# A change to a kernel

A Trainium2 kernel in raw Bass. Each change is traced through the code before it is run; then its result is given, and at the end why.

## The inputs

From the reference program:

~~~python
kernel_name = 'mk_recurrent_d2_jaxref_r4_5c9c62'
~~~

The reference program's inputs, by name, type and shape:

~~~text
L0_attn_x: float32 [8, 512, 256]
L0_attn_W_in: float32 [256, 64]
L0_attn_b_in: float32 [64]
L0_attn_W_gate: float32 [256, 256]
L0_attn_b_gate: float32 [256]
L0_attn_A: float32 [64, 64]
L0_attn_Bm: float32 [64, 64]
L0_attn_C: float32 [256, 64]
L0_attn_D: float32 [256, 64]
L0_attn_W_out: float32 [256, 256]
L0_attn_b_out: float32 [256]
L0_ffn_wf: float32 [256, 256]
L0_ffn_uf: float32 [256, 256]
L0_ffn_bf: float32 [256]
L0_ffn_wi: float32 [256, 256]
L0_ffn_ui: float32 [256, 256]
L0_ffn_bi: float32 [256]
L0_ffn_wc: float32 [256, 256]
L0_ffn_uc: float32 [256, 256]
L0_ffn_bc: float32 [256]
L0_ffn_wo: float32 [256, 256]
L0_ffn_uo: float32 [256, 256]
L0_ffn_bo: float32 [256]
L0_ffn_in_c: float32 [256]
L1_attn_W_key: float32 [256, 256]
L1_attn_W_query: float32 [256, 256]
L1_attn_W_value: float32 [256, 256]
L1_attn_W_proj: float32 [256, 256]
L1_ffn_prototypes: float32 [32, 256]
L1_ffn_B: float32 [32, 16, 256]
L1_ffn_A: float32 [32, 256, 16]
L1_ffn_bias: float32 [32, 256]
L1_ffn_temp: float32 []
~~~

## The kernel

This version passes the check below. Parts that the changes do not touch are left out, as marked.

~~~python
from contextlib import ExitStack
import concourse.bass as bass
from concourse import mybir
F32 = mybir.dt.float32
BF16 = mybir.dt.bfloat16
U32 = mybir.dt.uint32
ALU = mybir.AluOpType
ACT = mybir.ActivationFunctionType
AX = mybir.AxisListType
B, T, D = 8, 512, 256
ST = 64
P = 128
KT = D // P
NT = T // P
H, HD = 16, 16
NP, RANK = 32, 16
NR = NP * RANK
HALF = T // 2
STEPS = T // B // 2
EPS = 1e-5
SPLIT = 3
PAIRS = [(0, 0), (0, 1), (0, 2), (1, 0), (1, 1), (2, 0)]
BLOCKS = [(0, 3), (3, 2), (5, 1)]
KS = len(PAIRS) * HD
KM = KS + 2
SCORE_SCALE = float(D) ** -1.0 * float(HD) ** -0.5
# ... lines 27 to 29 left out
G = 4
GH = H // G
# ... lines 32 to 34 left out
TQ = 5 * GH // 2
# ... lines 36 to 41 left out
    def __init__(self, handle, per, step=1, credit=1):
        self.sem, self.per, self.step, self.credit = handle, per, step, credit
    def at(self, it, n):
        return it * (self.per * self.step) + (n * self.step + self.credit)
def two_layers(nc, a, out):
    ctx = ExitStack()
    with ctx:
        def sb(name, shape, dt=F32):
            return ctx.enter_context(nc.sbuf_tensor(name, shape, dt))
        def sem(name):
            return ctx.enter_context(nc.semaphore(name))
        def count(name, per, credit=1):
            return Count(sem(name), per, credit=credit)
        def dcount(name, per):
            return Count(sem(name), per, step=16, credit=16)
        xt_d = nc.dram_tensor("xt_d", (B, P, KT, T), F32, kind="Internal").ap()
        st_d = nc.dram_tensor("st_d", (B, P, 2, NT), F32, kind="Internal").ap()
        gt_d = nc.dram_tensor("gt_d", (B, P, KT, T), F32, kind="Internal").ap()
        wx_d = nc.dram_tensor("wx_d", (B, P, NT, D), F32, kind="Internal").ap()
        x1_d = nc.dram_tensor("x1_d", (B, P, NT, D), F32, kind="Internal").ap()
        qk_d = nc.dram_tensor("qk_d", (SPLIT, 2, HD, H, T), BF16, kind="Internal").ap()
        HU = sb("HU", [P, B, T])
        w_cd = sb("w_cd", [P, D])
        w_out = sb("w_out", [P, KT, D])
        w_qk = sb("w_qk", [P, 2, KT, D])
        w_v = sb("w_v", [P, KT, D])
# ... lines 68 to 87 left out
        Q6 = sb("Q6", [P, H, T], BF16)
        K6 = sb("K6", [P, H, T], BF16)
        XT = sb("XT", [P, KT, T])
        GT = sb("GT", [P, KT, T])
# ... lines 92 to 94 left out
        YS = sb("YS", [P, KT, T])
        SG = sb("SG", [P, NT, D])
        S1 = sb("S1", [P, NT, D])
        XT1 = sb("XT1", [P, KT, T])
        QF = sb("QF", [P, 2 * KT, T])
        QB = sb("QB", [P, SPLIT, 2 * KT, T], BF16)
        OS = sb("OS", [P, T])
# ... lines 102 to 113 left out
        dst = sb("dst", [P, NT, NP])
# ... lines 115 to 123 left out
        nm = sb("nm", [P, G, GH, NT])
        nmh = sb("nmh", [GH * NT, G, P], BF16)
        nml = sb("nml", [GH * NT, G, P], BF16)
        AT = sb("AT", [P, NT, D])
        rec = sb("rec", [P, NT, NT])
        ARENA = 2 * 4 * PW + NR // P * T + T + NT * H * 32
# ... lines 130 to 154 left out
        CT = part(KT, T)
        c0 = part(KT)
        TG = part(3, KT, HALF)
        GS = part(KT, HALF)
# ... lines 159 to 164 left out
        HMT = part(NR // P, T)
        HM = part(T)
        VA = part(NT, H, 32)
        R1 = YS[:, :, :].rearrange("p a b -> p (a b)").rearrange("p (t o) -> p t o", t=NT)
        bo = OS[:, 0:D]
        AO = QF[:, 0:KT, :]
# ... lines 171 to 173 left out
        ld_b = sem("ld_b")
# ... lines 175 to 179 left out
        a_x = [dcount(f"a_x{s}", 1) for s in range(2)]
# ... lines 181 to 183 left out
        a_xn = count("a_xn", 2)
        a_tr = count("a_tr", 2 * KT)
        a_xt = count("a_xt", 2 * KT)
        a_u = count("a_u", 2)
        a_ue = count("a_ue", 2)
        a_sx = [dcount(f"a_sx{s}", 1) for s in range(2)]
        a_ss = [dcount(f"a_ss{s}", 1) for s in range(2)]
        c_x = [dcount(f"c_x{n}", 1) for n in range(2)]
        c_u = [count(f"c_u{n}", 1) for n in range(2)]
        c_mm = count("c_mm", 2 * STEPS)
        c_h = count("c_h", 2 * STEPS)
        c_z = count("c_z", 2 * 5)
        c_t = count("c_t", 2 * 8, 7)
        c_w = count("c_w", 2)
        c_c = count("c_c", 2 * 4, 5)
        c_hs = [count(f"c_hs{n}", n + 1) for n in range(2)]
# ... lines 200 to 205 stand in the diff
        f_set = sem("f_set")
        l_xt, l_gt, l_wx, l_x, l_st = (dcount(n, 1) for n in ("l_xt", "l_gt", "l_wx", "l_x", "l_st"))
        x_n = count("x_n", NT)
        y_mm = count("y_mm", KT)
        y_v = count("y_v", KT)
        y_p = count("y_p", 2)
        g_h = count("g_h", 1)
        p_xn = count("p_xn", 1)
        p_hq = count("p_hq", 1)
        g_t = count("g_t", 3)
        p_sg = count("p_sg", 1)
        s_mm = count("s_mm", 2)
        s_v = count("s_v", 2)
        s_p = count("s_p", 2)
        n_st = count("n_st", 2 * NT)
        n_rs = count("n_rs", 2)
        n_mr = count("n_mr", 2)
        n_xn = count("n_xn", NT)
        n_x2 = count("n_x2", NT)
        n_tr = count("n_tr", KT)
        n_xt = count("n_xt", KT)
        q_mm = count("q_mm", 4)
        q_e = count("q_e", 4)
# ... lines 229 to 235 stand in the diff
        v_mm = count("v_mm", 2)
        v_e = count("v_e", 2)
        d_mm = count("d_mm", 1)
        d_v = count("d_v", 14)
        d_p = count("d_p", 1)
        d_e = count("d_e", 1)
        d_m = count("d_m", 2 * NT)
        m_mm = count("m_mm", G * SU)
        m_r = count("m_r", G * SU)
        m_t = count("m_t", G)
        m_a = count("m_a", G)
        m_h = count("m_h", G)
        m_ld = [dcount(f"m_ld{n}", 2) for n in range(G)]
        h_mm = count("h_mm", NT)
        h_v = count("h_v", NT)
        h_t = count("h_t", NT)
        h_e = count("h_e", NT)
        w_t = count("w_t", 1)
        w_e = count("w_e", NT)
# ... lines 255 to 267 left out
        z_v = count("z_v", 2 * 2, 7)
        z_o = dcount("z_o", 1)
        x_v = a["L0_attn_x"].rearrange("b (j p) d -> b p j d", p=P)
        o_view = out.rearrange("b (j p) d -> b p j d", p=P)
        def rows(w):
            return w.rearrange("(k p) n -> p k n", p=P)
        loads_in = [
            (w_in, rows(a["W_in"])), (b_in[ST:P, :], a["b_in"].rearrange("(p o) -> p o", o=1)),
        ]
        loads = [
            (w_ab[0:ST, 0:ST], a["A"]), (w_ab[ST:P, 0:ST], a["Bm"]),
            (b_z[:, 0], a["bf"]), (b_z[:, 1], a["bi"]), (b_z[:, 2], a["bc"]),
            (b_z[:, 3], a["b_gate"]), (c0, a["in_c"]),
            (w_x[:, 0], rows(a["wfT"])), (w_x[:, 1], rows(a["wiT"])), (w_x[:, 2], rows(a["wcT"])),
            (w_c[:, 0], rows(a["ufT"])), (w_c[:, 1], rows(a["uiT"])), (w_c[:, 2], rows(a["ucT"])),
            (w_gate, rows(a["W_gate"])), (w_wo, rows(a["woT"])),
            (w_pt[:, :, :], rows(a["protoT"])), (ntemp[:, :], a["temp"].partition_broadcast(P)),
        ]
# ... lines 286 to 292 stand in the diff
        ]
        block = ctx.enter_context(nc.Block())
        @block.sync
        def _(sp):
            for s in (*a_x, *a_sx, *a_ss, *c_x, c_gs, c_ws, l_xt, l_gt, l_wx, l_x, l_st, q_st, x_sv,
                      x_ld, *q_ld, *m_ld, z_o):
                sp.sem_inc(s.sem, s.credit)
            def load_input(g, s):
                sp.dma_start(xin[s][:, :, :], x_v[bass.ds(g * 2 + s, 1)].rearrange("o p j d -> p (o j) d")
                             ).then_inc(a_x[s].sem, 16)
            def prepass(g, more):
                for s in range(2):
                    sp.wait_ge(a_xn.sem, a_xn.at(g, s + 1))
                    if more:
                        load_input(g + 1, s)
# ... lines 308 to 316 left out
            for dst, src in loads_in:
                sp.dma_start(dst, src).then_inc(ld_in, 16)
            for dst, src in loads:
                sp.dma_start(dst, src).then_inc(ld_w, 16)
# ... lines 321 to 338 left out
            for dst, src in loads_b:
                sp.dma_start(dst, src).then_inc(ld_b, 16)
# ... lines 341 to 347 left out
            def hold():
                sp.sem_inc(carried, 1)
            def load_gates(b):
                one = bass.ds(b, 1)
                sp.wait_ge(y_p.sem, y_p.at(b, 0))
                hold()
                sp.wait_ge(p_sg.sem, p_sg.at(b, 0))
                hold()
                sp.wait_ge(x_n.sem, x_n.at(b, 0))
                sp.dma_start(XT[:, :, :], xt_d[one].rearrange("o p k t -> p (o k) t")).then_inc(l_xt.sem, 16)
                sp.dma_start(GT[:, :, :], gt_d[one].rearrange("o p k t -> p (o k) t")).then_inc(l_gt.sem, 16)
                sp.dma_start(WX[:, :, :], wx_d[one].rearrange("o p j d -> p (o j) d")).then_inc(l_wx.sem, 16)
                sp.dma_start(stb[:, :, :], st_d[one].rearrange("o p c j -> p (o c) j")).then_inc(l_st.sem, 16)
            def load_rows(b):
                sp.wait_ge(x_sv.sem, x_sv.at(b, 0))
                hold()
                sp.wait_ge(n_xn.sem, n_xn.at(b, 0))
                sp.dma_start(X1[:, :, :], x_v[bass.ds(b, 1)].rearrange("o p j d -> p (o j) d")).then_inc(l_x.sem, 16)
            def save_x1(b):
                sp.wait_ge(s_p.sem, s_p.at(b, 2))
                sp.dma_start(x1_d[bass.ds(b, 1)].rearrange("o p j d -> p (o j) d"), X1[:, :, :]
                             ).then_inc(x_sv.sem, 16)
            def load_x1(b, after):
                if after:
                    sp.wait_ge(s_mm.sem, s_mm.at(b + 2, 2))
                    hold()
                sp.wait_ge(x_sv.sem, x_sv.at(b, 1))
                sp.dma_start(R1, x1_d[bass.ds(b, 1)].rearrange("o p j d -> p (o j) d")).then_inc(x_ld.sem, 16)
            def save_operands(b, n):
                if n == 0:
# ... lines 378 to 389 stand in the diff
                    hold()
                heads = slice(g * GH, (g + 1) * GH)
# ... lines 392 to 419 stand in the diff
                if more:
                    save_operands(b + 1, 1)
# ... lines 422 to 432 stand in the diff
            load_rows(0)
            save_half(B - 1, 0)
            save_half(B - 1, 1)
# ... lines 436 to 448 stand in the diff
                stage2(b, True)
                stage3(b, True)
                stage0(b + 1, True)
            stage1(B - 2, True, False)
            stage2(B - 2, True)
            stage3(B - 2, True)
            stage0(B - 1, False)
            stage1(B - 1, False, False)
            stage2(B - 1, False)
            load_x1(B - 1, False)
            sp.wait_ge(z_o.sem, 16 * (B + 1))
        @block.gpsimd
        def _(pool):
            g_ = nc.gpsimd
            for s in (a_rs, a_mr, n_mr, y_p, s_p, p_xn, p_hq, p_sg, n_rs, q_r, d_p, *c_u, *c_hs):
# ... lines 464 to 531 left out
            g_.memset(VA[:, :, :, HD:HD + 1], 1.0).then_inc(f_set, 1)
# ... lines 533 to 565 left out
            def remainder(b, n):
                pool.wait_ge(q_s.sem, q_s.at(b, 2 if n == 0 else 5))
                g_.tensor_tensor(QF[:, KT:], QF[:, KT:], QB[:, n, KT:], ALU.subtract).then_inc(q_r.sem, 1)
# ... lines 569 to 593 left out
            pool.wait_ge(ld_b, 16 * len(loads_b))
# ... lines 595 to 616 left out
        def _(pe):
# ... lines 618 to 640 left out
            def half(b, n):
                work = []
                for z in range(3):
                    for m in range(KT):
                        o = PS[:, z, m * HALF:(m + 1) * HALF]
                        w = slice(m * P, (m + 1) * P)
                        for k in range(KT):
                            work.append((o, w_x[:, z, k, w], XB[:, n, k], k == 0, False, None, z, m))
                        for k in range(KT):
                            work.append((o, w_c[:, z, k, w], CT[:, k, n * HALF:(n + 1) * HALF], False,
                                         k == KT - 1, c_z if m == k == 1 else None, z, m))
                for m in range(KT):
                    for k in range(KT):
                        work.append((PS[:, 3, m * HALF:(m + 1) * HALF], w_gate[:, k, m * P:(m + 1) * P],
                                     XB[:, n, k], k == 0, k == 1, c_z if m == k == 1 else None, 3, m))
                for j in range(2):
                    for k in range(KT):
                        work.append((PS[:, 4, j * D:(j + 1) * D], XB[:, n, k, j * P:(j + 1) * P], w_wo[:, k],
# ... lines 659 to 662 left out
                for s, (o, lhs, rhs, first, last, done, z, m) in enumerate(work):
# ... lines 664 to 667 left out
                    if m == 0 and first:
                        if z < 3:
                            pe.wait_ge(c_t.sem, c_t.at(b, 8 * n - 8 + 2 * z + 2))
                        elif z == 3:
# ... lines 672 to 674 left out
                    if z == 0 and m == 0 and not first and s == KT:
                        pe.wait_ge(c_c.sem, c_c.at(b, 4 * n - 4))
                    mm = pe.matmul(o, lhs, rhs, start=first, stop=last)
# ... lines 678 to 691 left out
            pe.wait_ge(ld_b, 16 * len(loads_b))
# ... lines 693 to 709 left out
            def leave(b, n):
                if n == 0:
                    pe.wait_ge(w_e.sem, w_e.at(b, 0))
# ... lines 713 to 719 left out
            def normal_turn(b):
                pe.wait_ge(z_v.sem, z_v.at(b - 1, -2))
# ... lines 722 to 727 left out
            def query_key(b, n):
                if n == 0:
                    pe.wait_ge(n_xt.sem, n_xt.at(b, KT))
                elif n > 1:
                    pe.wait_ge(q_e.sem, q_e.at(b, n - 1))
                for k in range(KT):
                    mm = pe.matmul(PS[:, 6 + n % 2, :], w_qk[:, n // 2, k, n % 2 * P:(n % 2 + 1) * P],
# ... lines 735 to 739 left out
                    for k in range(KT):
                        mm = pe.matmul(PS[:, 6, j * NP:(j + 1) * NP], XT1[:, k, j * P:(j + 1) * P],
                                       w_pt[:, k], start=(k == 0), stop=(k == KT - 1))
                mm.then_inc(d_mm.sem, 1)
            def value(b, p, more):
                if more:
                    pe.wait_ge(s_v.sem, s_v.at(b + 1, p + 1))
                elif p == 0:
                    pe.wait_ge(w_e.sem, w_e.at(b, NT))
                for j in (2 * p, 2 * p + 1):
                    for k in range(KT):
                        mm = pe.matmul(tokens(6, j), XT1[:, k, j * P:(j + 1) * P], w_v[:, k],
                                       start=(k == 0), stop=(k == KT - 1))
                mm.then_inc(v_mm.sem, 1)
            def low_rank(b, j, more):
                if j:
# ... lines 756 to 762 stand in the diff
                                   start=(k == 0), stop=(k == KT - 1))
                mm.then_inc(h_mm.sem, 1)
            def low_rank_turn(b, j, more):
                if j:
                    pe.wait_ge(h_e.sem, h_e.at(b, j))
                elif more:
                    pe.wait_ge(y_v.sem, y_v.at(b + 1, 2))
                pe.wait_ge(h_v.sem, h_v.at(b, j + 1))
                for n in range(NR // P):
                    mm = pe.transpose(PS[:, 7, n * P:(n + 1) * P], HM[:, n * P:(n + 1) * P], ident[:, :])
                mm.then_inc(h_t.sem, 1)
            def weights_turn(b):
                pe.wait_ge(h_v.sem, h_v.at(b, NT))
                pe.transpose(PS[:, 6, 0:P], wm[:, :, :].rearrange("p j n -> p (j n)"), ident[:, :]
                             ).then_inc(w_t.sem, 1)
            def experts(b, n, more):
                if n == 0:
                    pe.wait_ge(h_e.sem, h_e.at(b, NT))
                    pe.wait_ge(w_e.sem, w_e.at(b, NT))
# ... lines 782 to 793 left out
            def scores(b, g, u):
                i, h, n = ROWS[u]
                bank = u % 3
                if u == 0:
                    pe.wait_ge(q_ld[g].sem, q_ld[g].at(b, 2 * len(BLOCKS)))
                elif u == 2:
                    pe.wait_ge(m_h.sem, m_h.at(b, g))
                elif u > 2:
                    pe.wait_ge(m_r.sem, m_r.at(b, g * SU + u - 2))
                w = (i + 1) * P
                for e in range(n):
                    pe.matmul(PS[:, bank, e * w:(e + 1) * w], Q6[0:KS, g * GH + h + e, i * P:(i + 1) * P],
                              K6[0:KS, g * GH + h + e, 0:w], start=True, stop=False)
# ... lines 807 to 809 left out
            def maxima_turn(b, g):
                pe.wait_ge(m_r.sem, m_r.at(b, (g + 1) * SU))
                pe.transpose(PS[0:GH * NT, SU % 3, 0:P], nm[:, g].rearrange("p h i -> p (h i)"), ident[:, :]
                             ).then_inc(m_t.sem, 1)
            def turned_tile(b, h, kt, bank, at):
                w = T - kt * P
                pe.matmul(PS[:, bank, at:at + w], K6[0:KM, h, kt * P:(kt + 1) * P],
                          Q6[0:KM, h, kt * P:T], start=True, stop=False)
                return pe.matmul(PS[:, bank, at:at + P], identb[:, :], negmask_t[:, :],
                                 start=False, stop=True)
            def turned(b, g, k):
                if k == 0:
                    pe.wait_ge(m_ld[g].sem, m_ld[g].at(b, 2))
                pe.wait_ge(t_e.sem, t_e.at(b, g * TQ + k - 1))
                h, bank = g * GH + k // 5 * 2 + k % 5 // 2, 3 + k % 2
# ... lines 825 to 827 left out
                elif k % 5 % 2 == 0:
# ... lines 829 to 833 left out
            def values(b, g):
# ... lines 835 to 838 left out
                for kt in range(NT):
                    for j in range(GH):
                        w = T - kt * P
                        at = P_AT[kt]
                        mm = pe.matmul(PS[32 * j:32 * j + 32, 5, kt * P:T], VA[:, kt, GH * g + j],
# ... lines 844 to 871 left out
            def stage(b, g, side, nxt):
                for k in range(TQ):
                    turned(b, g, k)
                    if nxt is not None:
# ... lines 876 to 881 left out
            def stage0(b, more, first=False):
                side = {n: [] for n in range(TQ)}
                if more:
                    side[0].append(lambda: leave(b + 1, 0))
                    side[1].append(lambda: leave(b + 1, 1))
                if not first:
                    side[1].append(lambda: values(b - 1, 3))
                    side[3].append(lambda: values_turn(b - 1, 3))
                    side[6].append(lambda: heads_turn(b - 1, True))
                    side[8].append(lambda: project(b - 1, 0))
                    side[9].append(lambda: project(b - 1, 1))
                side[3].append(lambda: value(b, 0, more))
                side[4].append(lambda: value(b, 1, more))
                stage(b, 0, side, (b, 1))
            def stage1(b, more):
                side = {1: [lambda: values(b, 0)], 3: [lambda: values_turn(b, 0)]}
                if more:
                    side[1].append(lambda: normal_turn(b + 1))
                    for n in range(4):
                        side.setdefault(3 + n, []).append(lambda n=n: query_key(b + 1, n))
                    side[8] = [lambda: distance(b + 1)]
                stage(b, 1, side, (b, 2))
            def stage2(b, more):
                side = {0: [], 1: [lambda: values(b, 1)], 2: [], 3: [lambda: values_turn(b, 1)]}
                for n, k in enumerate((0, 2, 3, 4, 5, 6, 7, 8)):
                    side.setdefault(k, []).append(lambda n=n: experts(b, n, more))
                stage(b, 2, side, (b, 3))
            def stage3(b, more, more2):
                side = {1: [lambda: values(b, 2)], 3: [lambda: values_turn(b, 2)]}
                if more2:
                    side.setdefault(1, []).append(lambda: mix(b + 2, 0, True))
                    side.setdefault(2, []).append(lambda: mix(b + 2, 1, True))
                if more:
                    for j in range(NT):
                        side.setdefault(3 + j, []).append(lambda j=j: low_rank(b + 1, j, more2))
                        side.setdefault(4 + j, []).append(lambda j=j: low_rank_turn(b + 1, j, more2))
                    side[8] = [lambda: weights_turn(b + 1)]
                    for j in range(1, NT):
                        side[3 + j].reverse()
                stage(b, 3, side, (b + 1, 0) if more else None)
            for m in range(KT):
                mix(0, m, False)
# ... lines 924 to 929 stand in the diff
            pe.wait_ge(f_e, 2)
            pe.wait_ge(f_p2, 1)
# ... lines 932 to 943 stand in the diff
            stage0(0, True, first=True)
            with pe.Fori(0, B - 2) as b:
                stage1(b, True)
                stage2(b, True)
                stage3(b, True, True)
                stage0(b + 1, True)
            stage1(B - 2, True)
            stage2(B - 2, True)
            stage3(B - 2, True, False)
            stage0(B - 1, False)
            stage1(B - 1, False)
            stage2(B - 1, False)
            stage3(B - 1, False, False)
            values(B - 1, 3)
            values_turn(B - 1, 3)
# ... lines 959 to 962 left out
        def _(act):
            s_ = nc.scalar
            for s in (a_xt, c_h, c_t, g_t, n_x2, n_xt, q_e, d_e, h_e, e_t, t_e, o_e, r_e, x_n, a_ue, g_h, m_a, n_xn,
                      w_e):
# ... lines 967 to 985 left out
            def half(b, n):
                for s in range(STEPS):
# ... lines 988 to 993 left out
                    if s in tasks:
# ... lines 995 to 1001 left out
                        dst = TG[:, z, m] if z < 3 else GS[:, m]
                        s_.activation(dst, PS[:, z, m * HALF:(m + 1) * HALF], ACT.Tanh,
# ... lines 1004 to 1018 left out
            def hidden(b, n):
# ... lines 1020 to 1022 left out
                elif n == 1:
# ... lines 1024 to 1029 left out
                    s_.activation(SG[:, :, :], SG[:, :, :], ACT.Identity, scale=0.5, bias=half1[:, 0:1]
                                  ).then_inc(g_t.sem, 1)
            def open_gate(b):
                act.wait_ge(l_gt.sem, l_gt.at(b, 1))
                s_.activation(GT[:, :, :], GT[:, :, :], ACT.Identity, scale=0.5, bias=half1[:, 0:1]
                              ).then_inc(g_h.sem, 1)
            def normalise(b):
                act.wait_ge(n_mr.sem, n_mr.at(b, 2))
                for j in range(NT):
                    s_.activation(S1[:, j], X1[:, j], ACT.Identity, scale=rst[:, j:j + 1],
                                  bias=mrs[:, j:j + 1]).then_inc(n_xn.sem, 1)
            def take_weights(b):
                act.wait_ge(w_t.sem, w_t.at(b, 1))
                act.wait_ge(e_mm.sem, e_mm.at(b, 0))
                for j in range(NT):
                    s_.copy(wmt[j * NP:(j + 1) * NP, j], PS[j * NP:(j + 1) * NP, 6, 0:P]).then_inc(w_e.sem, 1)
# ... lines 1046 to 1051 stand in the diff
                    act.wait_ge(n_tr.sem, n_tr.at(b, k + 1))
                    s_.copy(XT1[:, k], PS[:, 6 + k, :]).then_inc(n_xt.sem, 1)
            def square(b):
                act.wait_ge(n_xn.sem, n_xn.at(b, NT))
                for j in range(NT):
                    s_.activation(SG[:, j], S1[:, j], ACT.Square, accum_out=x2[:, j:j + 1]
                                  ).then_inc(n_x2.sem, 1)
            def take_query_key(b, n):
                if n == 0:
                    act.wait_ge(z_mm.sem, z_mm.at(b - 1, 0))
                act.wait_ge(q_mm.sem, q_mm.at(b, n + 1))
                s_.copy(QF[:, n], PS[:, 6 + n % 2, :]).then_inc(q_e.sem, 1)
            def second_odds(b):
                act.wait_ge(d_v.sem, d_v.at(b, 8))
                s_.activation(odds[:, :], odds[:, :], ACT.Exp, scale=ntemp[:, 0:1]).then_inc(d_e.sem, 1)
            def take_low_rank(b, j):
                act.wait_ge(h_t.sem, h_t.at(b, j + 1))
                s_.copy(HMT[:, :, j * P:(j + 1) * P],
                        PS[:, 7, :].rearrange("p (n q) -> p n q", q=P)).then_inc(h_e.sem, 1)
# ... lines 1071 to 1076 left out
            def exp(b, g, k):
# ... lines 1078 to 1085 left out
                else:
                    at = k % 5 % 2 * T
                    s_.activation(PR[:, g % 2, j, at:at + T], PS[:, bank, :],
# ... lines 1089 to 1093 left out
            def take_heads(b, ahead=1):
                act.wait_ge(q_s.sem, q_s.at(b + ahead, 2 * SPLIT))
                for k in range(KT):
                    act.wait_ge(r_t.sem, r_t.at(b, k + 1))
                    s_.copy(AO[:, k], PS[:, 6 + k, :]).then_inc(r_e.sem, 1)
            def store(b):
                act.wait_ge(z_v.sem, z_v.at(b, 4))
                act.dma_start(o_view[bass.ds(b, 1)].rearrange("o p j d -> p (o j) d"), SG2[:, :, :]
                              ).then_inc(z_o.sem, 16)
            def run(steps, n):
                for step in steps.get(n, ()):
                    step()
            def stage(b, g, side):
                for k in range(TQ):
                    exp(b, g, k)
                    run(side, k)
            def stage0(b, more, first=False):
                side = {7: [lambda: maxima_high(b, 1)]}
                if not first:
# ... lines 1113 to 1119 stand in the diff
                if more:
# ... lines 1121 to 1127 stand in the diff
            def stage2(b, more, more2):
                side = {2: [lambda: take_values(b, 1)], 7: [lambda: maxima_high(b, 3)],
                        5: [lambda: expert_gate(b, 0)], 9: [lambda: expert_gate(b, 1)]}
                if more2:
                    side[0] = [lambda: hidden(b + 2, 0)]
# ... lines 1133 to 1139 stand in the diff
            def stage3(b, more):
                side = {2: [lambda: take_values(b, 2)]}
                if more:
# ... lines 1143 to 1148 stand in the diff
            open_gate(0)
            normal_again(0)
            for n in range(3):
                hidden(0, n)
            normalise(0)
            take_normal(0)
            square(0)
# ... lines 1156 to 1169 stand in the diff
            stage3(0, True)
            stage0(1, True)
            with act.Fori(1, B - 2) as b:
                stage1(b, True)
                stage2(b, True, True)
                stage3(b, True)
                stage0(b + 1, True)
            stage1(B - 2, True)
            stage2(B - 2, True, False)
            stage3(B - 2, True)
            stage0(B - 1, False)
            stage1(B - 1, False)
            stage2(B - 1, False, False)
            stage3(B - 1, False)
            take_values(B - 1, 3)
            take_heads(B - 1, 0)
            store(B - 1)
        @block.vector
        def _(dve):
            v_ = nc.vector
            for s in (a_st, a_xn, c_w, c_c, n_st, q_s, q_d, v_e, d_v, d_m, m_r, m_h, h_v,
                      e_v, o_r, o_v, z_v, y_v, s_v):
                dve.sem_inc(s.sem, s.credit)
            def hold():
                v_.memset(scratch[:, :], 0.0)
            v_.memset(HB[0:ST, 0], 0.0)
            v_.memset(w_ab[:, ST:], 0.0).then_inc(init, 1)
            def aggregate(st, b, base, parts, to):
                dve.wait_ge(st.sem, st.at(b, base + NT))
                hold()
                for j in range(NT):
                    v_.bn_aggr(to[:, j], parts[:, j]).then_inc(st.sem, 1)
# ... lines 1202 to 1216 left out
            v_.tensor_copy(CT, c0.unsqueeze(2).to_broadcast([P, KT, T])).then_inc(init, 1)
# ... lines 1218 to 1227 left out
            v_.memset(K6[KS:P, :, :], 1.0).then_inc(init, 1)
            v_.memset(wmt[:, :, :], 0.0).then_inc(init, 1)
            def half(b, n):
                c = CT[:, :, n * HALF:(n + 1) * HALF]
                dve.wait_ge(c_t.sem, c_t.at(b, 8 * n + 6))
                v_.scalar_tensor_tensor(out=c, in0=TG[:, 0], scalar=1.0, in1=c, op0=ALU.add, op1=ALU.mult
                                        ).then_inc(c_c.sem, 1)
                v_.scalar_tensor_tensor(out=CA, in0=TG[:, 1], scalar=1.0, in1=TG[:, 2], op0=ALU.add,
                                        op1=ALU.mult).then_inc(c_c.sem, 1)
                dve.wait_ge(c_c.sem, c_c.at(b, 4 * n + 2))
                v_.tensor_tensor(c, c, CA, ALU.add).then_inc(c_c.sem, 1)
                dve.wait_ge(c_c.sem, c_c.at(b, 4 * n + 3))
                v_.tensor_scalar(c, c, 0.5, None, ALU.mult).then_inc(c_c.sem, 1)
                dve.wait_ge(c_z.sem, c_z.at(b, 5 * n + 5))
                dve.wait_ge(c_ws.sem, c_ws.at(b, n))
                v_.tensor_copy(WS, PS[:, 4, :].rearrange("p (j d) -> p j d", d=D)).then_inc(c_w.sem, 1)
# ... lines 1244 to 1249 stand in the diff
                v_.tensor_tensor(UC[:, 2 * n:2 * n + 2], PS[:, n, :].rearrange("p (j d) -> p j d", d=D),
                                 bo[:, :].unsqueeze(1).to_broadcast([P, 2, D]), ALU.add).then_inc(f_e, 1)
            def mixed(b, m):
                if m == 0:
                    dve.wait_ge(l_xt.sem, l_xt.at(b, 1))
                dve.wait_ge(y_mm.sem, y_mm.at(b, m + 1))
                v_.tensor_tensor(YS[:, m], PS[:, 6 + m, :], XT[:, m], ALU.subtract).then_inc(y_v.sem, 1)
            def left(b, n):
                if n == 0:
                    dve.wait_ge(p_xn.sem, p_xn.at(b, 1))
                dve.wait_ge(s_mm.sem, s_mm.at(b, n + 1))
                v_.tensor_tensor(S1[:, 2 * n:2 * n + 2], PS[:, 6 + n, :].rearrange("p (j d) -> p j d", d=D),
                                 XNB[:, 2 * n:2 * n + 2], ALU.add).then_inc(s_v.sem, 1)
            def gather_statistics(b):
                dve.wait_ge(s_p.sem, s_p.at(b, 2))
                hold()
# ... lines 1266 to 1268 left out
            Q, K = slice(0, KT), slice(KT, 2 * KT)
            def split(b, n, c):
                if n == 0:
                    dve.wait_ge(q_e.sem, q_e.at(b, 2 if c == Q else 4))
                    dve.wait_ge(q_st.sem, q_st.at(b, 0))
                elif c == Q:
# ... lines 1275 to 1277 left out
                v_.tensor_copy(QB[:, n, c], QF[:, c]).then_inc(q_s.sem, 1)
            def remainder(b, n):
                dve.wait_ge(q_s.sem, q_s.at(b, 1 if n == 0 else 3))
                v_.tensor_tensor(QF[:, Q], QF[:, Q], QB[:, n, Q], ALU.subtract).then_inc(q_d.sem, 1)
            def value(b, p):
# ... lines 1283 to 1285 left out
                v_.tensor_scalar(VA[:, 2 * p:2 * p + 2, :, 0:HD].rearrange("p j h d -> p (j h) d"),
                                 PS[:, 6 + p, :].rearrange("p (j d) -> p j d", d=HD), OUT_SCALE, None, ALU.mult
                                 ).then_inc(v_e.sem, 1)
            def distance(b):
                dve.wait_ge(d_mm.sem, d_mm.at(b, 1))
                v_.scalar_tensor_tensor(out=dst[:, :, :],
# ... lines 1292 to 1296 left out
                v_.tensor_tensor(dst[:, :, :], dst[:, :, :],
# ... lines 1298 to 1300 left out
                v_.tensor_scalar(dst[:, :, :], dst[:, :, :], 0.0, None, ALU.min).then_inc(d_v.sem, 1)
                dve.wait_ge(d_v.sem, d_v.at(b, 3))
                hold()
                for j in range(NT):
                    v_.max(top[:, j], dst[:, j]).then_inc(d_m.sem, 1)
                dve.wait_ge(d_m.sem, d_m.at(b, NT))
                hold()
                for j in range(NT):
                    v_.max_index(topi[:, j], top[:, j], dst[:, j]).then_inc(d_m.sem, 1)
# ... lines 1310 to 1353 left out
            def maxima_low(b, g):
                dve.wait_ge(m_a.sem, m_a.at(b, g + 1))
                v_.tensor_tensor(nml[:, g], PS[0:GH * NT, SU % 3, 0:P], nmh[:, g], ALU.subtract
                                 ).then_inc(m_h.sem, 1)
            def divide(b, g):
# ... lines 1359 to 1361 left out
                o = PS[:, 5, :].rearrange("p (j n d) -> p j n d", n=GH, d=32)
                v_.reciprocal(rec[:, :, :], o[:, :, :, HD]).then_inc(o_r.sem, 1)
                dve.wait_ge(o_r.sem, o_r.at(b, g + 1))
                v_.tensor_tensor(AT[:, :, g * 64:(g + 1) * 64].rearrange("p j (n d) -> p j n d", d=HD),
                                 o[:, :, :, 0:HD], rec[:, :, :].unsqueeze(3).to_broadcast([P, NT, GH, HD]),
                                 ALU.mult).then_inc(o_v.sem, 1)
            def finish(b, p):
                dve.wait_ge(z_mm.sem, z_mm.at(b, p + 1))
                v_.tensor_tensor(SG2[:, 2 * p:2 * p + 2], PS[:, 6 + p, :].rearrange("p (j d) -> p j d", d=D),
                                 SG2[:, 2 * p:2 * p + 2], ALU.mult).then_inc(z_v.sem, 1)
            def add_rows(b):
                dve.wait_ge(x_ld.sem, x_ld.at(b, 1))
                dve.wait_ge(z_v.sem, z_v.at(b, 2))
                for p in range(2):
                    v_.scalar_tensor_tensor(out=SG2[:, 2 * p:2 * p + 2], in0=SG2[:, 2 * p:2 * p + 2],
                                            scalar=0.5 * OUT_SCALE, in1=R1[:, 2 * p:2 * p + 2],
                                            op0=ALU.mult, op1=ALU.add).then_inc(z_v.sem, 1)
            def stage(side, nxt):
                for u in range(SU):
                    if nxt is not None:
# ... lines 1382 to 1384 left out
                if nxt is not None:
                    maxima_low(*nxt)
            def stage0(b, more, first=False):
                side = {n: [] for n in range(SU)}
                if more:
                    side[1].append(lambda: left(b + 1, 0))
                    side[3].append(lambda: left(b + 1, 1))
                if not first:
                    side[6].append(lambda: divide(b - 1, 3))
                side[8].append(lambda: value(b, 0))
                side[9].append(lambda: value(b, 1))
                if more:
                    side[10].append(lambda: gather_statistics(b + 1))
                stage(side, (b, 1))
                if not first:
                    finish(b - 1, 0)
                    finish(b - 1, 1)
            def stage1(b, more, first=False):
                side = {6: [lambda: divide(b, 0)]}
                if not first:
# ... lines 1405 to 1424 left out
            def stage3(b, more, more2):
                side = {7: [lambda: divide(b, 2)]}
                if more2:
                    side[3] = [lambda: mixed(b + 2, 0)]
                    side[5] = [lambda: mixed(b + 2, 1)]
# ... lines 1430 to 1434 left out
                else:
                    stage(side, None)
            dve.wait_ge(f_p2, 1)
            for m in range(KT):
                mixed(0, m)
            for n in range(2):
                left(0, n)
            gather_statistics(0)
            split(0, 0, Q)
            remainder(0, 0)
            split(0, 0, K)
            split(0, 1, Q)
            remainder(0, 1)
            split(0, 2, Q)
            split(0, 1, K)
            distance(0)
# ... lines 1451 to 1461 stand in the diff
            stage2(0, True)
            stage3(0, True, True)
            stage0(1, True)
            with dve.Fori(1, B - 2) as b:
                stage1(b, True)
                stage2(b, True)
                stage3(b, True, True)
                stage0(b + 1, True)
            stage1(B - 2, True)
            stage2(B - 2, True)
            stage3(B - 2, True, False)
            stage0(B - 1, False)
            stage1(B - 1, False)
            stage2(B - 1, False)
            stage3(B - 1, False, False)
            divide(B - 1, 3)
# ... lines 1478 to 1480 left out
_SHAPE = ((B, T, D), "float32")
def _layout(inputs):
# ... lines 1483 to 1487 left out
    w = {"L0_attn_x": c(i["L0_attn_x"]), "W_in": c(i[s + "W_in"]), "W_gate": c(i[s + "W_gate"]),
         "A": c(i[s + "A"]), "Bm": c(i[s + "Bm"]), "CT": c(i[s + "C"].T), "DT": c(i[s + "D"].T),
         "W_out": c(i[s + "W_out"]), "b_in": c(i[s + "b_in"]), "b_gate": c(i[s + "b_gate"]),
         "b_out": c(i[s + "b_out"])}
    for n in ("wf", "uf", "wi", "ui", "wc", "uc", "wo", "uo"):
        w[n + "T"] = c(i[f + n].T)
    w["bo"] = c(i[f + "bo"])
    w["b_gate"] = c(w["b_gate"].reshape(KT, P).T)
    for n in ("bf", "bi", "bc", "in_c"):
        w[n] = c(i[f + n].reshape(KT, P).T)
    for n, m in (("WqT", "W_query"), ("WkT", "W_key"), ("WvT", "W_value"), ("WpT", "W_proj")):
        w[n] = c(i["L1_attn_" + m].T)
    w["BT"] = c(i["L1_ffn_B"].reshape(NR, D).T)
    w["AT"] = c(i["L1_ffn_A"].transpose(0, 2, 1).reshape(NR, D))
    w["protoT"] = c(i["L1_ffn_prototypes"].T)
# ... lines 1503 to 1518 left out
~~~

## The check

Each version is built for the chip and then run in the instruction-level simulator with its race detector on. The run must end, and the outputs must be finite and agree with the reference within bounds. A version can fail by a data race, a semaphore race, a deadlock, NaN or inf, wrong values, a read of memory that it has not written, or a refusal by the build. The simulator fills memory that was never written with NaN and refuses most reads of bytes that still belong to an earlier tile. The race detector takes semaphore waits and drains, with what follows from them, as order. Queue order serves between TensorE's matmuls and transposes, except in the row-tile case below; on another engine it does not order a compute instruction's write after an earlier compute instruction's read, whatever the distance. It also counts as data races, when nothing orders them, two engines on one PSUM bank and 32-partition quadrant, reads included; two matmuls from different row tiles of one tiling mode into one bank and quadrant; and two Pool instructions in which different Q7 cores both read or both write the same 16 partitions, the cores being counted from each operand's start partition. A wait on an engine's compute instruction covers its earlier compute instructions. Most reads of SBUF or PSUM bytes last written under another tensor's name are refused, padding included.

## Change 1, to the kernel above

~~~diff
--- before.py
+++ after.py
@@ -200,6 +200,7 @@
         c_gs = dcount("c_gs", 2)
         c_ws = dcount("c_ws", 2)
         f_p2 = sem("f_p2")
+        w_p = sem("w_p")
         f_e = sem("f_e")
         f_pe = sem("f_pe")
         f_act = sem("f_act")
@@ -229,7 +230,7 @@
         q_s = count("q_s", 2 * SPLIT)
         q_d = count("q_d", 2)
         q_r = count("q_r", 2)
-        q_st = dcount("q_st", 2 * KT * SPLIT)
+        q_st = dcount("q_st", SPLIT)
         x_sv = dcount("x_sv", 1)
         x_ld = dcount("x_ld", 1)
         q_ld = [dcount(f"q_ld{n}", 2 * len(BLOCKS)) for n in range(G)]
@@ -286,7 +287,8 @@
         loads_b = [
             (w_uo, rows(a["uoT"])), (w_cd[0:ST, :], a["CT"]), (w_cd[ST:P, :], a["DT"]),
             (w_out[:, :, :], rows(a["W_out"])),
-            (w_qk[:, 0], rows(a["WqT"])), (w_qk[:, 1], rows(a["WkT"])), (w_v[:, :, :], rows(a["WvT"])),
+            (QF[:, 0, :].rearrange("p (k n) -> p k n", k=KT), rows(a["WqT"])),
+            (QF[:, 1, :].rearrange("p (k n) -> p k n", k=KT), rows(a["WkT"])), (w_v[:, :, :], rows(a["WvT"])),
             (w_pr[:, :, :], rows(a["WpT"])), (w_b[:, :, :], rows(a["BT"])), (w_a[:, :, :], rows(a["AT"])),
             *((w_bias[j * NP:(j + 1) * NP, :], a["bias"]) for j in range(NT)),
             (bout[:, :], a["b_out"].partition_broadcast(P)), (bo[:, :], a["bo"].partition_broadcast(P)),
@@ -378,12 +380,10 @@
                     sp.wait_ge(q_ld[G - 1].sem, q_ld[G - 1].at(b, 0))
                     hold()
                 sp.wait_ge(q_s.sem, q_s.at(b, (2, 5, 6)[n]))
-                for c in range(2):
-                    for m in range(KT):
-                        sp.dma_start(qk_d[n, c, :, m * H // 2:(m + 1) * H // 2].rearrange("d h t -> h d t"),
-                                     QB[:, n, c * KT + m]).then_inc(q_st.sem, 16)
+                sp.dma_start(qk_d[n].rearrange("c d h t -> (c d h) t").rearrange("(m p) t -> p m t", p=P), QB[:, n]
+                             ).then_inc(q_st.sem, 16)
             def load_operands(b, g, after):
-                sp.wait_ge(q_st.sem, q_st.at(b, 2 * KT * SPLIT))
+                sp.wait_ge(q_st.sem, q_st.at(b, SPLIT))
                 hold()
                 if after:
                     sp.wait_ge(t_mm.sem, t_mm.at(b - 1, (g + 1) * TQ))
@@ -392,28 +392,20 @@
                 for at, n in BLOCKS:
                     first = PAIRS[at][0]
                     rows_of = slice(at * HD, (at + n) * HD)
-                    sp.dma_start(Q6[rows_of, heads, :],
-                                 qk_d[first:first + 1, 0, :, heads].broadcast_to([n, HD, GH, T])
-                                 ).then_inc(q_ld[g].sem, 16)
-                    sp.dma_start(K6[rows_of, heads, :], qk_d[0:n, 1, :, heads]).then_inc(q_ld[g].sem, 16)
-            def take_maxima(b, g):
-                sp.wait_ge(m_h.sem, m_h.at(b, g + 1))
-                heads = slice(g * GH, (g + 1) * GH)
-                for row, part_of in ((KS, nmh), (KS + 1, nml)):
-                    sp.dma_start(Q6[row:row + 1, heads, :].rearrange("o h (i q) -> o (h i) q", q=P), part_of[:, g]
-                                 ).then_inc(m_ld[g].sem, 16)
+                    for dst, c, parts in ((Q6, 0, qk_d[first:first + 1, 0].broadcast_to([n, HD, H, T])),
+                                          (K6, 1, qk_d[0:n, 1])):
+                        sp.dma_start(dst[rows_of, heads, :], parts[:, :, heads].rearrange("r d h t -> d r h t")
+                                     ).then_inc(q_ld[g].sem, 16)
             def stage0(b, more, first=False):
                 if not first:
                     load_x1(b - 1, more)
                     load_operands(b, 3, True)
                 if more:
                     save_x1(b + 1)
-                take_maxima(b, 1)
             def stage1(b, more, more2):
                 if more2:
                     load_rows(b + 2)
                     load_gates(b + 2)
-                take_maxima(b, 2)
                 if more:
                     save_operands(b + 1, 0)
             def stage2(b, more):
@@ -422,11 +414,9 @@
                     save_operands(b + 1, 2)
                     load_operands(b + 1, 0, True)
                     load_operands(b + 1, 1, True)
-                take_maxima(b, 3)
             def stage3(b, more):
                 if more:
                     load_operands(b + 1, 2, True)
-                    take_maxima(b + 1, 0)
             sp.wait_ge(c_gs.sem, c_gs.at(1, 0))
             sp.wait_ge(c_ws.sem, c_ws.at(1, 0))
             load_gates(0)
@@ -436,13 +426,12 @@
             sp.wait_ge(c_gs.sem, 16 * (2 * B + 1))
             sp.wait_ge(c_ws.sem, 16 * (2 * B + 1))
             save_x1(0)
+            load_rows(1)
+            load_gates(1)
             for n in range(SPLIT):
                 save_operands(0, n)
             for g in range(G):
                 load_operands(0, g, False)
-            load_rows(1)
-            load_gates(1)
-            take_maxima(0, 0)
             stage0(0, True, first=True)
             with sp.Fori(0, B - 2) as b:
                 stage1(b, True, True)
@@ -756,7 +745,7 @@
                     pe.wait_ge(h_v.sem, h_v.at(b, j))
                 elif more:
                     pe.wait_ge(y_v.sem, y_v.at(b + 1, 1))
-                else:
+                elif more is not None:
                     pe.wait_ge(e_v.sem, e_v.at(b - 1, 2))
                 for k in range(KT):
                     mm = pe.matmul(PS[:, 6, :], XT1[:, k, j * P:(j + 1) * P], w_b[:, k],
@@ -924,6 +913,7 @@
             for n in range(2):
                 leave(0, n)
             normal_turn(0)
+            pe.wait_ge(w_p, 2)
             for n in range(4):
                 query_key(0, n)
             distance(0)
@@ -932,12 +922,13 @@
             pe.wait_ge(init, 8)
             pe.wait_ge(q_e.sem, q_e.at(0, 4))
             pe.wait_ge(d_v.sem, d_v.at(0, 1))
+            for j in range(NT):
+                low_rank(0, j, None)
+                low_rank_turn(0, j, None)
+            weights_turn(0)
+            pe.wait_ge(w_e.sem, w_e.at(0, NT))
             for m in range(KT):
                 mix(1, m, False)
-            for j in range(NT):
-                low_rank(0, j, True)
-                low_rank_turn(0, j, True)
-            weights_turn(0)
             for u in range(SU):
                 scores(0, 0, u)
             maxima_turn(0, 0)
@@ -1046,6 +1037,13 @@
             def maxima_high(b, g):
                 act.wait_ge(m_t.sem, m_t.at(b, g + 1))
                 s_.copy(nmh[:, g], PS[0:GH * NT, SU % 3, 0:P]).then_inc(m_a.sem, 1)
+            def take_maxima(b, g):
+                heads = slice(g * GH, (g + 1) * GH)
+                act.wait_ge(m_a.sem, m_a.at(b, g + 1))
+                act.wait_ge(m_h.sem, m_h.at(b, g + 1))
+                for row, part_of in ((KS, nmh), (KS + 1, nml)):
+                    act.dma_start(Q6[row:row + 1, heads, :].rearrange("o h (i q) -> o (h i) q", q=P), part_of[:, g]
+                                  ).then_inc(m_ld[g].sem, 16)
             def take_normal(b):
                 act.wait_ge(v_mm.sem, v_mm.at(b, 0))
                 for k in range(KT):
@@ -1113,7 +1111,8 @@
                     side[2] = [lambda: take_values(b - 1, 3)]
                     side[6] = [lambda: take_heads(b - 1)]
                 if more:
-                    side[8] = [lambda: normalise(b + 1)]
+                    side[9] = [lambda: normalise(b + 1)]
+                side[8] = [lambda: take_maxima(b, 1)]
                 stage(b, 0, side)
             def stage1(b, more, first=False):
                 side = {2: [lambda: take_values(b, 0)], 7: [lambda: maxima_high(b, 2)]}
@@ -1121,7 +1120,8 @@
                     side[1] = [lambda: take_normal(b + 1)]
                     for n in range(4):
                         side.setdefault(3 + n, []).append(lambda n=n: take_query_key(b + 1, n))
-                    side[8] = [lambda: square(b + 1)]
+                    side[9] = [lambda: square(b + 1)]
+                side[8] = [lambda: take_maxima(b, 2)]
                 if not first:
                     side.setdefault(4, []).append(lambda: store(b - 1))
                 stage(b, 1, side)
@@ -1133,7 +1133,8 @@
                     side[1] = [lambda: hidden(b + 2, 1)]
                     side[3] = [lambda: hidden(b + 2, 2)]
                     side[6] = [lambda: normal_again(b + 2)]
-                    side[8] = [lambda: open_gate(b + 2)]
+                    side[7].append(lambda: open_gate(b + 2))
+                side[8] = [lambda: take_maxima(b, 3)]
                 if more:
                     side[4] = [lambda: second_odds(b + 1)]
                 stage(b, 2, side)
@@ -1143,6 +1144,7 @@
                     for j in range(NT):
                         side[4 + j] = [lambda j=j: take_low_rank(b + 1, j)]
                     side[7].insert(0, lambda: maxima_high(b + 1, 0))
+                    side[8] = [lambda: take_maxima(b + 1, 0)]
                     side[9] = [lambda: take_weights(b + 1)]
                 stage(b, 3, side)
             act.wait_ge(init, 8)
@@ -1156,14 +1158,15 @@
             for n in range(4):
                 take_query_key(0, n)
             second_odds(0)
+            for j in range(NT):
+                take_low_rank(0, j)
+            take_weights(0)
             open_gate(1)
             for n in range(3):
                 hidden(1, n)
             normal_again(1)
-            for j in range(NT):
-                take_low_rank(0, j)
-            take_weights(0)
             maxima_high(0, 0)
+            take_maxima(0, 0)
             stage0(0, True, first=True)
             stage1(0, True, first=True)
             stage2(0, True, True)
@@ -1244,6 +1247,10 @@
             with dve.Fori(0, B) as b:
                 half(b, 0)
                 half(b, 1)
+            dve.wait_ge(ld_b, 16 * len(loads_b))
+            for n in range(2):
+                v_.tensor_copy(w_qk[:, n].rearrange("p k (d h) -> p k d h", h=H),
+                               QF[:, n, :].rearrange("p (k h d) -> p k d h", k=KT, h=H)).then_inc(w_p, 1)
             dve.wait_ge(f_pe, 1)
             v_.tensor_copy(p2[:, :], PS[:, 5, 0:NP]).then_inc(f_p2, 1)
             for n in range(2):
@@ -1451,11 +1458,11 @@
             split(0, 2, K)
             odds_apart(0)
             choose(0)
-            for m in range(KT):
-                mixed(1, m)
             dve.wait_ge(f_set, 2)
             for j in range(NT):
                 weigh(0, j)
+            for m in range(KT):
+                mixed(1, m)
             stage({}, (0, 0))
             stage0(0, True, first=True)
             stage1(0, True, first=True)
~~~

### Trace

1. Hunks in order.
 - New semaphore `w_p`.
 - `q_st` goes from 12 to 3 DMAs per batch.
 - `loads_b` puts WqT and WkT into `QF[:, 0]` and `QF[:, 1]`, not `w_qk`.
 - `save_operands` is one DMA per split part. `load_operands` waits for 3 stores and reads in (d r) order.
 - `take_maxima` leaves the sync queue, and `load_rows(1)`/`load_gates(1)` go before the saves.
 - PE: `low_rank` gets a `None` case, waits for `w_p`, and runs `low_rank(0)` before `mix(1)`, with a `w_e` wait between.
 - Scalar: `take_maxima` at side 8. `normalise` and `square` go to 9, `open_gate` to 7, and the prologue is reordered.
 - Vector: two copies QF to `w_qk`, and `weigh(0)` goes before `mixed(1)`.

2. Staging shapes. `QF[:, 0, :]` has 512 fp32, and `(k n)` with k=2 gives n=256, matching `rows(a["WqT"])`. The copy reads `(k h d)` and writes `(d h)`, 2·16·16 on both sides. Column d·16+h of `w_qk` now holds head h, component d. Three free dims and fp32 SBUF operands are legal for this `tensor_copy` on VectorE.

3. Are the staged bytes ordered? The copy follows `dve.wait_ge(ld_b, 16 * len(loads_b))`, and the list length is unchanged. PE reads `w_qk` after `pe.wait_ge(w_p, 2)`. The next printed write of QF is `s_.copy(QF[:, n], ...)` after `q_mm.at(0, n + 1)`, whose matmul comes after `w_p`. So the read of QF precedes its overwrite. Could `ld_b` wait on the vector queue behind itself? PE also waits for `ld_b` in the same region and DVE has left its loop, so no printed cycle appears. Whether QF has an alias in the earlier phases stands in omitted lines.

4. Store addressing. `query_key` n yields columns n%2·128 onward, so partition p of block m has d = 8m + p//16, h = p%16. In `qk_d[n]`, `(c d h)` is c·256 + d·16 + h = (2c+m)·128 + p. `QB[:, n]` is [128, 4, 512], and the target `p m t` is the same. Each row lands at its own d and h.

5. Load addressing. For block (0, 3), `parts[:, :, heads]` is [3,16,4,512], turned to [16,3,4,512]. Its destination has 48 rows, so row 3d+r takes component d, part r. Q6 uses part `first`, K6 part r, with the same order on both sides. The contraction sums 96 rows, and each row pair is still Q[first][d]·K[r][d]. Pairs (0,0),(0,1),(0,2),(1,0),(1,1),(2,0) all remain. Row order changes nothing but rounding.

6. Counts. `q_st.at(b, 3)` = 48b+64, that is credit 16 plus 3(b+1) DMAs. `split` waits for `q_st.at(b, 0)` = 48b+16, all stores of b-1. Both are full totals, so partial DMA increments cannot stand in. `m_ld` is still two DMAs of 16, and `at(b, 2)` = 32b+48 needs the credit and every DMA. `take_maxima(b+1, g)` follows `scores(b+1, g)`, after PE's wait in `turned(b, g, 0)`.

7. Lost waits on sync: `m_h` used to gate what followed. `save_operands(b+1, 0)` overwrites `qk_d` and waits directly only for `q_ld[G - 1]`. Are the loads of groups 0 to 2 of batch b finished? It also waits for `q_s.at(b+1, 2)`. `split(..., K)` needs `q_e` 4, which needs `query_key(b+1, 3)` on PE in stage 1 at k=6. Before that, PE waited for `q_ld[0]` and `q_ld[1]` in earlier stages. It waits for `q_ld[2]` at `scores(b, 2, 0)`, the first unit of `(b, 2)`; its place in the loop is omitted, but it should fall in the first trips. On that placement the chain covers all three groups.

8. Other sync work. `load_rows` keeps `x_sv` and `n_xn`; `load_gates` keeps `y_p`, `p_sg`, `x_n`; `load_operands` keeps `t_mm.at(b - 1, (g + 1) * TQ)`, after both readers of a group. In the prologue, `load_rows(1)` needs `save_x1(0)` and `normalise(0)`, which depend on neither `save_operands(0)` nor later loads.

9. Maxima on the scalar queue. The DMA reads `nmh` (ScalarE's own write) and `nml`. Both `m_a` and `m_h` are waited for before it is issued. Rows 96 and 97 of Q6 were last read by `turned(b-1, g)`. `load_operands(b, g)` waited for that, `scores` waited for the load, and `m_h` follows `scores`. The later rewrite of `nmh` follows PE's `m_ld` wait through `m_t`. That access is ordered.

10. Can side 8 lock up? ScalarE has issued exp 0 to 8 when it waits for `m_h`. PE's `turned` k=9 waits for `t_e.at(.., g*TQ+8)`, eight exps, already done, so PE can finish its scores. VectorE must reach `maxima_low` after its side jobs. In stage 0 these are `left`, `divide`, `value` and `gather_statistics`. Their printed inputs come from PE, Pool or ScalarE positions at or before 6, none from the moved `normalise` at 9.

11. Stages 1 and 2 hold the same question. `square(b+1)` and `expert_gate(b, 1)` now stand behind the maxima wait. A vector job inside those stages that needed either one before `maxima_low` would close a cycle. The vector lists there are omitted. PE issues `distance` and the last `experts` only at k=8, so their vector consumers would more naturally stand later. No printed line puts them inside. In stage 3, `take_weights` at 9 feeds PE through `w_e`, with no printed vector use.

12. Prologue banks. `low_rank(0, 0, None)` writes bank 6 after `q_e.at(0, 4)` and `d_v.at(0, 1)`, so the query/key and distance reads are over. Bank 7's earlier read is also under `q_e`. `mix(1, m)` writes 6 and 7 after `w_e.at(0, NT)`. `take_weights` follows `take_low_rank` on ScalarE and so covers both reads. VectorE now runs `weigh` before `mixed(1)`, matching PE's order. ScalarE serves `take_low_rank` before `open_gate(1)`, matching as well. `second_odds(0)` stays ahead of them.

13. Dictionary edits. In stage 2, `side[7]` exists before `append`. In stage 3, `side[7]` comes from j=3 before `insert`. `take_maxima` for group 1 runs in each stage 0, group 0 in the prologue and in stage 3 for b+1: eight each.

14. Weighing. Layout, counts and the traced orders close. The riskiest new access is the `qk_d` overwrite without the old `m_h` gate, closed by `sp.wait_ge(q_s.sem, q_s.at(b, (2, 5, 6)[n]))` through PE's `q_ld` waits. What remains is a possible deadlock from the omitted vector lists, or an omitted alias of QF. A pass is forecast.

Verdict before the run: it passes the check (chance of passing: 76 in 100).

### Result

The version failed with a data race.

~~~text
RaceCondition: Single-core race (core 0)
WRITE(YS) without proper synchronization with prior op WRITE(YS) that updates x_ld to 128, but this WRITE only waited on x_ld >= 112. Both are SDMA packets (numbered per (queue, engine) ring, over the whole run, in the order their producers registered them): prior is packets on HWDGE queue of SP (qSPDynamicHW) engines 0,1,2,3,4,5,6,7,8,9,10,11,12,13,14,15 (#371 on engine 0); current is packets on HWDGE queue of SP (qSPDynamicHW) engines 0,1,2,3,4,5,6,7,8,9,10,11,12,13,14,15 (#378 on engine 0): same ring (engine 0), but no packet from #371 up to (not including) #378 carries DMB or WB, and a bit [cut]
Prior Instruction I-512 :  SP DMACopy wait:S[x_sv]>=128 out=[dt.float32@YS_set:[[1024, 128], [1, 1024]]] in=[dt.float32@x1_d_set+786432:[[1024, 128], [1, 1024]]] queue=qSPDynamicHW mode=Copy oob_is_err=True cce_op=AluOpType.bypass single_packet=False ant_dge_precooked=True  update:S[x_ld]+=16
Current Instruction I-524 :  SP DMACopy wait:S[x_sv]>=144 out=[dt.float32@YS_set:[[1024, 128], [1, 1024]]] in=[dt.float32@x1_d_set+917504:[[1024, 128], [1, 1024]]] queue=qSPDynamicHW mode=Copy oob_is_err=True cce_op=AluOpType.bypass single_packet=False ant_dge_precooked=True  update:S[x_ld]+=16
~~~

## Trying a fix

Both writes are `load_x1` into R1, a view of YS. `x_ld` has credit 16 and 16 per batch, so 128 belongs to b = 6, and the current write, with `x_sv` >= 144, to b = 7; the cut note concerns ring order. Called with `after` False, `load_x1(B - 1, False)` waits only for `x_sv`. Before the change, `take_maxima(b, 3)` made SP wait for `m_h` in `stage2(B - 1)`, which likely covered `add_rows(6)` and its `x_ld` >= 128. Moving `take_maxima` off SP removed that order. The repair must order the load after the previous `add_rows` has waited for and read R1: `z_v.at(b - 1, 4)` says exactly this. The `else` branch also serves `load_x1(B - 2, False)`; with `after` True, `s_mm` stays.

~~~diff
--- before.py
+++ after.py
@@ -373,5 +373,7 @@
                 if after:
                     sp.wait_ge(s_mm.sem, s_mm.at(b + 2, 2))
-                    hold()
+                else:
+                    sp.wait_ge(z_v.sem, z_v.at(b - 1, 4))
+                hold()
                 sp.wait_ge(x_sv.sem, x_sv.at(b, 1))
                 sp.dma_start(R1, x1_d[bass.ds(b, 1)].rearrange("o p j d -> p (o j) d")).then_inc(x_ld.sem, 16)
~~~

For b = 7 the new wait is 4·6 + 4 + 7 = 35, reached by the second increment of `add_rows(6)`, which itself needed `x_ld` >= 128. That orders both the old write and its read before the new write. For b = 6 the wait is 31. Neither count depends on the load it gates, so no cycle appears. The failure came at the last load of R1, so little remains unrun; the final values or a late race are the remaining risk. Chance of passing: 88 in 100.

The patched version passed the check.

The run confirms that the wait on `z_v` closes the reported race and that the outputs agree; the patched version was not run on a chip. This is a cure, and it keeps the maxima on the scalar queue. The wait of 31 for load 6 was not tested alone, and the failing run reported no race there; a wait placed only before the tail's `load_x1(B - 1, False)` would touch less. That `m_h` covered `add_rows(6)` follows from printed lines: in `stage1(7)` ScalarE runs `store(6)`, which waits for `z_v.at(6, 4)`, before `maxima_high(7, 2)`, and the removed sync call `take_maxima(7, 2)` waited for the `m_h` that comes after it.

## Why change 1 failed

A DMA that overwrites a buffer last read by a compute instruction on another engine needs a wait that covers both the earlier write and that reader; a wait on its source rows need not cover either, and here it covered neither. The Trainium skill's page on DMA says that one queue does not order a DMA after an earlier DMA's write, so the two loads' places on sync give no such cover. Before the change, waits for `m_h` of batch 7 on sync did.

A chip would be harmed: besides the two writes, load 7 can replace `R1` before `add_rows(6)` reads it.

The trace in hindsight. Step 7 opened the right question, "Lost waits on sync: `m_h` used to gate what followed", but tested only `save_operands`. Step 8, "Other sync work", went through `load_rows`, `load_gates` and `load_operands`, and did not visit `load_x1`.

The printed sync program showed the gap. After the removals, the calls from `stage0(B - 1, False)` on shrink to `load_x1(6, False)`, `load_operands(7, 3, True)` and `load_x1(7, False)`. `finish(6, ...)` stands at the end of VectorE's `stage0(7)`, and `add_rows(6)` needs its `z_v`. The waits left on sync, on `q_st`, on `t_mm` of batch 6 and on `x_sv`, could not imply that.

Step 14 therefore named the wrong riskiest access: the `qk_d` overwrite was not what the message reported.

To carry over. When waits are moved off a DMA-issuing queue, list every later DMA on that queue, the last trips with their false flags included. For each, name the wait that still covers the previous write and the last read of its destination.
